# A change to a kernel

A Trainium2 kernel in Tile for eight cores. Each change is traced through the code before it is run; then its result is given, and at the end why.

## The inputs

From the reference program:

~~~python
kernel_name = 'mk_adj_resnorm_d2_adj_r2_33b544'
_drawn_inputs = setup_float32
def setup_float32(seed: int=0):
    np.random.seed(seed)
    _w = jnp.asarray
    def _rec_inputs():
        import jax
        import jax.numpy as jnp
        _gk = jax.random.key(0)
        x = -0.000929 + 1 * jax.random.normal(jax.random.fold_in(_gk, 1), (8192, 128), jnp.float32)
        _a = jax.random.bernoulli(jax.random.fold_in(_gk, 2), 0.000244141, (8192, 8192))
        _a = jnp.logical_or(_a, jnp.swapaxes(_a, -1, -2))
        _a = jnp.logical_or(_a, jnp.eye(8192, dtype=bool))
        _af = _a.astype(jnp.float32)
        _af = _af * jax.random.uniform(jax.random.fold_in(_gk, 3), (8192, 8192), jnp.float32, 0.05, 1)
        adj = _af
        return (x, adj)
    x, adj = _rec_inputs()
    def _L0_gnn_setup():
        import jax, jax.numpy as jnp
        import numpy as np
        N = 4096
        IN_DIM = 128
        OUT_DIM = 128
        key = jax.random.key(0)
        k1, k2, k3, k4 = jax.random.split(key, 4)
        X = jax.random.normal(k1, (N, IN_DIM), dtype=jnp.float32)
        A = jax.random.uniform(k2, (N, N), dtype=jnp.float32)
        limit = float(np.sqrt(6.0 / (IN_DIM + OUT_DIM)))
        W = jax.random.uniform(k3, (OUT_DIM, IN_DIM), dtype=jnp.float32, minval=-limit, maxval=limit)
        b = jnp.zeros((OUT_DIM,), dtype=jnp.float32)
        return {'X': X, 'A': A, 'W': W, 'b': b}
    _L0_gnn_all = _L0_gnn_setup()
    _L0_gnn_in = {k: v for k, v in _L0_gnn_all.items() if k in ('W', 'b')}
    del _L0_gnn_all
    def _L1_gnn_setup():
        import jax, jax.numpy as jnp
        import numpy as np
        N = 8192
        F_IN = 128
        F_OUT = 128
        K = 3
        key = jax.random.key(0)
        k1, k2, k3 = jax.random.split(key, 3)
        x = jax.random.normal(k1, (N, F_IN), dtype=jnp.float32)
        L_tilde = jax.random.normal(k2, (N, N), dtype=jnp.float32) / jnp.sqrt(jnp.float32(N))
        weight = jax.random.normal(k3, (K, F_IN, F_OUT), dtype=jnp.float32) * (1.0 / np.sqrt(F_IN))
        bias = jnp.zeros((F_OUT,), dtype=jnp.float32)
        return {'x': x, 'L_tilde': L_tilde, 'weight': weight, 'bias': bias}
    _L1_gnn_all = _L1_gnn_setup()
    _L1_gnn_in = {k: v for k, v in _L1_gnn_all.items() if k in ('weight', 'bias')}
    del _L1_gnn_all
    return {'x': x, 'adj': adj, 'L0_gnn_W': _L0_gnn_in['W'], 'L0_gnn_b': _L0_gnn_in['b'], 'L1_gnn_weight': _L1_gnn_in['weight'], 'L1_gnn_bias': _L1_gnn_in['bias']}
def setup_float32(seed=0):
    import zlib
    import numpy as np
    out = dict(_drawn_inputs(seed))
    spreads = {'L0_gnn_b': (0.0, 0.1), 'L1_gnn_bias': (0.0, 0.335)}
    factors = {}
    for name, (base, spread) in spreads.items():
        noise = np.random.default_rng([zlib.crc32(name.encode()), seed]).standard_normal(out[name].shape)
        drawn = base * np.exp(spread * noise) if base else spread * noise
        out[name] = jnp.asarray(drawn.astype(out[name].dtype))
    for name, factor in factors.items():
        out[name] = (out[name] * factor).astype(out[name].dtype)
    return out
def setup_inputs():
    return {k: jnp.asarray(v).astype(jnp.bfloat16) for k, v in setup_float32(0).items()}
~~~

## The kernel

This version passes the check below.

~~~python
import concourse.bass as bass
import concourse.tile as tile
from concourse import mybir
BF = mybir.dt.bfloat16
F32 = mybir.dt.float32
AL = mybir.AluOpType
ACTF = mybir.ActivationFunctionType
ENG = mybir.EngineType
ALLC = [list(range(8))]
C8 = ("core_a", "core_b", "hbm")
def input_shard_spec():
    return {"x": (C8, None), "adj": (C8, None)}
def kernel(tc, ins, outs):
    nc = tc.nc
    x, adj = ins["x"], ins["adj"]
    out = outs[0]
    PSUM = bass.MemoryType.PSUM
    adjv = adj[:, :].rearrange("(m h i e) (q k) -> m e h q i k", m=8, h=2, i=32, e=2, q=4, k=2048)
    xv = x[:, :].rearrange("(p r) f -> p (r f)", p=128, r=8)
    outv = out[:, :].rearrange("(c t p e) f -> t p c (e f)", c=8, t=4, p=128, e=2)
    with (
        tc.sbuf_pool(name="keep", bufs=1) as keep,
        tc.sbuf_pool(name="sm", bufs=4) as sm,
        tc.sbuf_pool(name="big", bufs=2) as big,
        tc.tile_pool(name="acc", bufs=5, space=PSUM) as accp,
        tc.tile_pool(name="aux", bufs=3, space=PSUM) as auxp,
        tc.manual_schedule(engines={ENG.PE, ENG.DVE, ENG.Activation, ENG.SP, ENG.Pool}),
    ):
        AT = [keep.tile([128, 32, 128], F32, name=f"at{m}") for m in range(8)]
        ATb = [a[:].bitcast(BF).rearrange("p b (i e) -> p b i e", e=2) for a in AT]
        base = keep.tile([128, 8, 128], F32, name="base")
        P1 = keep.tile([128, 8, 128], F32, name="P1")
        xo = keep.tile([128, 8, 128], BF, name="xo")
        sel = keep.tile([128, 32], F32, name="sel")
        wl0 = keep.tile([128, 128], BF, name="wl0")
        wz = keep.tile([128, 2, 128], BF, name="wz")
        ones = keep.tile([1, 128], BF, name="ones")
        wk = keep.tile([128, 128], BF, name="wk")
        wcat = keep.tile([128, 3, 128], BF, name="wcat")
        b0 = keep.tile([1, 128], BF, name="b0")
        b1 = keep.tile([128, 128], BF, name="b1")
        dinv = keep.tile([128, 8], F32, name="dinv")
        one = keep.tile([128, 1], F32, name="one")
        mhalf = keep.tile([128, 1], F32, name="mhalf")
        eps = keep.tile([128, 1], F32, name="eps")
        def kt(row, a, m):
            return ATb[row][:, 4 * m + 2 * (a // 4) + a % 2, :, (a // 2) % 2]
        def mms(dst, row, ks, src, first, last):
            n = len(ks)
            for i, (a, m) in enumerate(ks):
                nc.tensor.matmul(
                    dst,
                    lhsT=kt(row, a, m),
                    rhs=src(a, m),
                    start=(first and i == 0),
                    stop=(last and i == n - 1),
                    skip_group_check=True,
                )
        def stats(pre):
            st = sm.tile([128, 6], F32, name="st")
            mv = sm.tile([128, 2], F32, name="mv")
            rs = sm.tile([128, 2], F32, name="rs")
            nc.vector.bn_stats(out=st[:], in_=pre)
            nc.vector.bn_aggr(out=mv[:], in_=st[:])
            nc.scalar.activation(rs[:, 0:1], mv[:, 1:2], ACTF.Sqrt, bias=eps[:])
            nc.vector.reciprocal(out=rs[:, 1:2], in_=rs[:, 0:1])
            return mv, rs
        acc = [accp.tile([128, 2, 128], F32, tag="acc", name="acc") for t in range(5)]
        live = {}
        def at(m):
            return acc[(m + 1) // 2][:, (m + 1) % 2, :]
        def b_norm(rows):
            st = sm.tile([128, 2, 6], F32, name="bst")
            mv = sm.tile([128, 2, 2], F32, name="bmv")
            rs = sm.tile([128, 2, 2], F32, name="brs")
            n = len(rows)
            for m in rows:
                nc.vector.scalar_tensor_tensor(
                    out=base[:, m, :], in0=at(m), scalar=dinv[:, m : m + 1], in1=base[:, m, :],
                    op0=AL.mult, op1=AL.add,
                )
            for i, m in enumerate(rows):
                nc.vector.bn_stats(out=st[:, i, :], in_=base[:, m, :])
            for i in range(n):
                nc.vector.bn_aggr(out=mv[:, i, :], in_=st[:, i, :])
            live[rows] = (mv, rs)
        def b_root(rows):
            mv, rs = live[rows]
            n = len(rows)
            nc.scalar.activation(rs[:, 0, 0:n], mv[:, 0:n, 1], ACTF.Sqrt, bias=eps[:])
        def b_turn(rows):
            mv, rs = live[rows]
            n, r0 = len(rows), rows[0]
            nc.vector.reciprocal(out=rs[:, 1, 0:n], in_=rs[:, 0, 0:n])
            x1b = big.tile([128, 2, 128], BF, tag="x1b", name="x1b")
            px = auxp.tile([128, 2, 128], BF, tag="aux", name="px1")
            for i, m in enumerate(rows):
                nc.vector.tensor_scalar(
                    out=x1b[:, i, :], in0=base[:, m, :], scalar1=mv[:, i, 0:1], scalar2=rs[:, 1, i : i + 1],
                    op0=AL.subtract, op1=AL.mult,
                )
            nc.gpsimd.tensor_tensor(
                out=base[:, r0 : r0 + n, :], in0=x1b[:, 0:n], in1=b1[:].unsqueeze(1).to_broadcast([128, n, 128]), op=AL.add
            )
            live[rows] = (x1b, px)
        def b_flip(rows):
            x1b, px = live[rows]
            n = len(rows)
            for i in range(n):
                nc.tensor.transpose(px[:, i, :], x1b[:, i, :], wz[:, 1, :])
            x1T = big.tile([128, 2, 128], BF, tag="x1T", name="x1T")
            nc.scalar.copy(x1T[:, 0:n], px[:, 0:n])
            live[rows] = x1T
        def b_mix(rows):
            x1T = live[rows]
            n = len(rows)
            pa = auxp.tile([128, 2, 2, 128], F32, tag="aux", name="pa")
            pb = auxp.tile([128, 2, 128], F32, tag="aux", name="pb")
            for i in range(n):
                nc.tensor.matmul(
                    pa[:, :, i, :], lhsT=x1T[:, i, :], rhs=wcat[:, 0:2, :], start=(i == 0), stop=(i == n - 1),
                    skip_group_check=True,
                )
            for i in range(n):
                nc.tensor.matmul(
                    pb[:, i, :], lhsT=x1T[:, i, :], rhs=wcat[:, 2, :], start=(i == 0), stop=(i == n - 1),
                    skip_group_check=True,
                )
            live[rows] = (pa, pb)
        def b_send(rows):
            n, r0 = len(rows), rows[0]
            nc.scalar.copy(xo[:, r0 : r0 + n, :], live[rows][0][:, 0, 0:n])
        def b_keep(rows):
            pa, pb = live[rows]
            n, r0 = len(rows), rows[0]
            nc.scalar.copy(P1[:, r0 : r0 + n, :], pa[:, 1, 0:n])
            nc.vector.tensor_tensor(
                out=base[:, r0 : r0 + n, :], in0=pb[:, 0:n], in1=base[:, r0 : r0 + n, :], op=AL.add
            )
        with tc.sbuf_pool(name="ph1", bufs=1) as ph1:
            nat = [ph1.tile([128, 2048], BF, name=f"nat{i}") for i in range(8)]
            YO = [ph1.tile([128, 2, 8, 128], BF, name=f"YO{t}") for t in range(4)]
            Y = [YO[m // 2][:, m % 2] for m in range(8)]
            G = [nat[m // 2][:, 1024 * (m % 2) : 1024 * (m % 2) + 1024].rearrange("p (a f) -> p a f", a=8) for m in range(8)]
            Q = [
                nat[4 + m // 2][:, 1024 * (m % 2) : 1024 * (m % 2) + 1024].rearrange("p (a f) -> p a f", a=8)
                for m in range(8)
            ]
            O = [YO[t][:].rearrange("p b a f -> p (b a f)").rearrange("p (r f) -> p r f", r=8) for t in range(4)]
            junk = P1[:].rearrange("p a f -> p (a f)").bitcast(BF)
            ym = [ph1.tile([128, 128], BF, name=f"ym{m}") for m in range(8)]
            junk2 = ph1.tile([128, 2048], BF, name="junk2")
            z = ph1.tile([128, 8, 128], F32, name="z")
            xin = z[:, 4:8, :].rearrange("p a f -> p (a f)").bitcast(BF)
            nc.scalar.dma_start(out=xin, in_=xv)
            nc.gpsimd.dma_start(out=wl0[:], in_=ins["L0_gnn_W"][:, :])
            nc.gpsimd.dma_start(out=b0[:], in_=ins["L0_gnn_b"][:].rearrange("(o f) -> o f", o=1))
            nc.gpsimd.memset(wz[:, 1, :], 0.0)
            nc.gpsimd.affine_select(
                out=wz[:, 1, :], in_=wz[:, 1, :], compare_op=AL.not_equal, fill=1.0, base=0, pattern=[[-1, 128]], channel_multiplier=1
            )
            nc.vector.memset(one[:], 1.0)
            nc.vector.memset(ones[:], 1.0)
            nc.vector.memset(mhalf[:], -0.5)
            nc.vector.memset(eps[:], 1e-5)
            warm = sm.tile([128, 1], F32, name="warm")
            nc.scalar.activation(warm[:], one[:], ACTF.Sqrt)
            for q in range(4):
                nc.vector.tensor_copy(out=sel[32 * q : 32 * q + 32, :], in_=wz[32 * q : 32 * q + 32, 1, 32 * q : 32 * q + 32])
            def prep_w():
                pw = auxp.tile([128, 128], BF, tag="aux", name="pw")
                nc.tensor.transpose(pw[:], wl0[:], wz[:, 1, :])
                nc.vector.tensor_copy(out=wz[:, 0, :], in_=pw[:])
            def prep_xt(h):
                px = auxp.tile([128, 2, 2, 128], BF, tag="aux", name="px")
                for j in range(4):
                    r = 4 * h + j
                    nc.tensor.transpose(px[:, j // 2, j % 2, :], xin[:, 128 * r : 128 * r + 128], wz[:, 1, :])
                for j in range(2):
                    nc.vector.tensor_copy(
                        out=xo[:].rearrange("f m (h e b d) -> f e (m h) b d", h=2, e=2, b=8, d=4)[:, :, :, :, 2 * h + j],
                        in_=px[:, j].rearrange("f e (m b) -> f e m b", m=16),
                    )
            def prep_z(t):
                pz = auxp.tile([128, 2, 2, 128], F32, tag="aux", name="pz")
                for e in range(2):
                    nc.tensor.matmul(
                        pz[:, e], lhsT=xo[:, 2 * t + e, :], rhs=wz[:], start=(e == 0), stop=False, skip_group_check=True
                    )
                    nc.tensor.matmul(
                        pz[:, e, 1, :], lhsT=ones[:], rhs=b0[:], start=False, stop=(e == 1), skip_group_check=True
                    )
                nc.vector.tensor_copy(out=z[:, 2 * t : 2 * t + 2, :], in_=pz[:, :, 0, :])
                nc.scalar.copy(base[:, 2 * t : 2 * t + 2, :], pz[:, :, 1, :])
            def prep_late():
                w3 = ins["L1_gnn_weight"]
                nc.sync.dma_start(out=wk[:], in_=w3[0, :, :])
                nc.sync.dma_start(out=wcat[:, 0, :], in_=w3[2, :, :])
                nc.sync.dma_start(out=wcat[:, 1, :], in_=w3[1, :, :])
                nc.sync.dma_start(out=b1[:], in_=ins["L1_gnn_bias"][:].rearrange("(o f) -> o f", o=1).to_broadcast([128, 128]))
                nc.gpsimd.tensor_tensor(out=wcat[:, 2, :], in0=wk[:], in1=wcat[:, 0, :], op=AL.subtract)
            def keep_warm(n):
                pf = auxp.tile([128, 4, 128], F32, tag="aux", name="pf")
                for i in range(n):
                    nc.tensor.matmul(pf[:], lhsT=wz[:, 1, :], rhs=xo[:, 0:4, :], start=(i == 0), stop=(i == n - 1))
            ysrc = lambda a, m: Y[m][:, a, :]
            started = set()
            def blk(r, k, h=(0, 1)):
                t = (r + 1) // 2
                ks = [(a, k) for a in range(4 * h[0], 4 * h[-1] + 4)]
                mms(at(r), r, ks, ysrc, first=(t not in started), last=(k == 7 and h[-1] == 1))
                started.add(t)
            def load_and_degree(m):
                D = sm.tile([128, 8], F32, name="D")
                for g in range(4):
                    nt = nat[(4 * m + g) % 8]
                    for h in range(2):
                        ld = nc.sync.dma_start(
                            out=nt[:, 1024 * h : 1024 * h + 1024], in_=adjv[m, g % 2, g // 2][:, :, 1024 * h : 1024 * h + 1024]
                        )
                        loads.append(ld.ins)
                        if len(loads) in GATE:
                            tc.add_manual_dep(
                                ld.ins, yops[GATE[len(loads)]].name,
                                mybir.DependencyInfo(mybir.DependencyClass.Sync, mybir.DependencyReason.DATA),
                                reason="this broadcast goes first",
                            )
                        if len(loads) > AHEAD:
                            tc.add_manual_dep(
                                ld.ins, loads[-1 - AHEAD].name,
                                mybir.DependencyInfo(mybir.DependencyClass.Sync, mybir.DependencyReason.DATA),
                                reason="few loads in flight, so that a broadcast does not queue behind many",
                            )
                    def turn(lo=0, hi=32):
                        nc.vector.transpose(
                            out=AT[m][:, lo:hi, 32 * g : 32 * g + 32].rearrange("p b (h i) -> p b h i", h=2),
                            in_=nt[:].bitcast(F32).rearrange("p (h b i) -> p b h i", h=2, i=16)[:, lo:hi],
                        )
                    def deg_dve(w, col, o=0):
                        nc.vector.tensor_scalar(
                            out=junk2[:, o : o + w], in0=nt[:, 0:w], scalar1=1.0, scalar2=0.0,
                            op0=AL.mult, op1=AL.add, accum_out=D[:, col : col + 1],
                        )
                    def deg_act(o, col):
                        nc.scalar.activation(
                            junk[:, o:2048], nt[:, o:2048], ACTF.Copy, accum_out=D[:, col : col + 1]
                        )
                    if m not in FAST:
                        if g == 3:
                            deg_dve(2048, g)
                        else:
                            deg_act(0, g)
                        turn()
                    else:
                        w = 1024 if g == 3 else 512
                        deg_act(w, 4 + g)
                        deg_dve(w, g, (0, 512, 0, 1024)[g])
                        if g < 3:
                            turn()
                        else:
                            turn(0, 16)
                            turn(16, 32)
                    if m == 0 and g == 0:
                        prep_w()
                    if m == 0 and g == 1:
                        prep_xt(0)
                        prep_xt(1)
                    if m < 4 and g == 2:
                        prep_z(m)
                pd = auxp.tile([128, 1], F32, tag="aux", name="pd")
                for g in range(4):
                    last = m not in FAST
                    nc.tensor.matmul(
                        pd[32 * g : 32 * g + 32, :], lhsT=sel[:], rhs=D[:, g : g + 1], start=True, stop=last,
                        skip_group_check=True,
                    )
                    if not last:
                        nc.tensor.matmul(
                            pd[32 * g : 32 * g + 32, :], lhsT=sel[:], rhs=D[:, g + 4 : g + 5], start=False, stop=True, skip_group_check=True
                        )
                return pd
            def make_y(m, pd):
                dg = sm.tile([128, 4], F32, name="dg")
                di = dinv[:, m : m + 1]
                eng = nc.vector if m in FAST else nc.gpsimd
                if m in FAST:
                    nc.scalar.activation(dg[:, 0:1], pd[:], ACTF.Sqrt, bias=one[:])
                else:
                    nc.scalar.activation(dg[:, 0:1], pd[:], ACTF.Identity, bias=one[:])
                eng.tensor_scalar(
                    out=dg[:, 1:2], in0=dg[:, 0:1], scalar1=0.0, scalar2=dg[:, 0:1], op0=AL.is_equal, op1=AL.add
                )
                eng.tensor_scalar(out=dg[:, 2:3], in0=dg[:, 0:1], scalar1=0.0, scalar2=None, op0=AL.is_gt)
                if m in FAST:
                    rop = nc.vector.reciprocal(out=dg[:, 3:4], in_=dg[:, 1:2])
                else:
                    rop = eng.tensor_tensor(out=dg[:, 3:4], in0=dg[:, 1:2], in1=mhalf[:], op=AL.pow)
                yops.append(rop.ins)
                eng.tensor_scalar(
                    out=ym[m][:], in0=z[:, m, :], scalar1=dg[:, 3:4], scalar2=dg[:, 2:3], op0=AL.mult, op1=AL.mult
                )
                return dg
            def own_part(m, dg):
                nc.gpsimd.tensor_tensor(out=dinv[:, m : m + 1], in0=dg[:, 2:3], in1=dg[:, 3:4], op=AL.mult)
                nc.gpsimd.tensor_scalar(
                    out=z[:, m, :], in0=ym[m][:], scalar1=dinv[:, m : m + 1], scalar2=0.0, op0=AL.mult, op1=AL.add
                )
                nc.gpsimd.tensor_tensor(out=base[:, m, :], in0=z[:, m, :], in1=base[:, m, :], op=AL.add)
            FAST = (5, 6, 7)
            AHEAD = 4
            GATE = {54: 5, 62: 6, 64: 6}
            loads, yops = [], []
            FILL = {3: 6, 4: 6}
            hold = (1, 2, 3, 4, 1, 0, 0)
            todo = []
            with tc.collective(replica_groups=ALLC, shared_outs=Y, sems=8) as cc:
                for m in range(8):
                    if m in FILL:
                        keep_warm(FILL[m])
                    pd = load_and_degree(m)
                    with tc.high_priority():
                        dg = make_y(m, pd)
                        cc.remote_dma_broadcast_einops(
                            Y[m], ym[m][:], remote_sem=cc.sems[m], repeat="R (a p) f -> S (R p) a f", sizes={"p": 16}
                        )
                    cc.wait_inc(cc.sems[m], 16, acquire=[Y[m]])
                    own_part(m, dg)
                    if m == 7:
                        prep_late()
                    if m < 7:
                        todo += [(m, k) for k in range(m)] + [(r, m) for r in range(m + 1)]
                        n = len(todo) - hold[m]
                        for r, k in todo[:n]:
                            blk(r, k)
                        todo = todo[n:]
            gsrc = lambda a, m: G[m][:, a, :]
            qsrc = lambda a, m: Q[m][:, a, :]
            acc2 = [accp.tile([128, 2, 128], F32, tag="acc", name="acc") for t in range(4)]
            al8 = lambda k: [(a, k) for a in range(8)]
            with tc.collective(replica_groups=ALLC, shared_outs=G, sems=8) as cc:
                def send(m):
                    cc.remote_dma_broadcast_einops(
                        G[m], xo[:, m, :], remote_sem=cc.sems[m], repeat="R (a p) f -> S (R p) a f", sizes={"p": 16}
                    )
                    cc.wait_inc(cc.sems[m], 16, acquire=[G[m]])
                def mix_send(rows, after=None):
                    b_mix(rows)
                    b_send(rows)
                    if after:
                        b_root(after)
                    for m in rows:
                        send(m)
                    b_keep(rows)
                def run(n):
                    for i in range(int(2 * n)):
                        blk(*fill.pop(0))
                halves = lambda blocks: [(r, k, (h,)) for r, k in blocks for h in range(2)]
                fill = halves([(7, k) for k in range(5)] + [(0, 7)])
                run(len(fill) / 2)
                fill = halves([(r, 7) for r in range(1, 7)] + [(7, k) for k in range(5, 8)])
                A, B, C, D, E = (0,), (1, 2), (3, 4), (5, 6), (7,)
                b_norm(A)
                b_root(A)
                b_turn(A)
                run(2)
                b_norm(B)
                run(2)
                b_flip(A)
                run(1)
                mix_send(A, B)
                b_turn(B)
                b_norm(C)
                run(2.5)
                b_flip(B)
                run(1.5)
                mix_send(B, C)
                b_turn(C)
                b_norm(D)
                hooks = {
                    2: [(b_flip, C)], 4: [(mix_send, C, D), (b_turn, D), (b_norm, E)], 7: [(b_flip, D)],
                    9: [(mix_send, D, E), (b_turn, E)], 12: [(b_flip, E)], 14: [(mix_send, E)],
                }
                for i in range(32):
                    k, r = divmod(i, 8)
                    mms(acc2[r // 2][:, r % 2, :], r, al8(k), gsrc, first=(k == 0 and r % 2 == 0), last=False)
                    for f, *groups in hooks.get(i, ()):
                        f(*groups)
            with tc.collective(replica_groups=ALLC, shared_outs=Q + O, sems=11) as cc:
                for t in range(4):
                    for r in (2 * t, 2 * t + 1):
                        for k in range(4, 8):
                            mms(acc2[t][:, r % 2, :], r, al8(k), gsrc, first=False, last=(k == 7))
                    qm = big.tile([128, 2, 128], BF, tag="snd", name="qm")
                    nc.vector.scalar_tensor_tensor(
                        out=qm[:], in0=acc2[t][:], scalar=2.0, in1=P1[:, 2 * t : 2 * t + 2, :],
                        op0=AL.mult, op1=AL.add,
                    )
                    for e in range(2):
                        cc.remote_dma_broadcast_einops(
                            Q[2 * t + e], qm[:, e, :], remote_sem=cc.sems[t],
                            repeat="R (a p) f -> S (R p) a f", sizes={"p": 16},
                        )
                    cc.wait_inc(cc.sems[t], 32, acquire=[Q[2 * t], Q[2 * t + 1]])
                a3 = [accp.tile([128, 2, 128], F32, tag="acc", name="acc") for t in range(5)]
                acc3 = [a3[t // 2] if t < 6 else a3[t - 3] for t in range(8)]
                bhl = big.tile([128, 2, 128], BF, tag="bhl", name="bhl")
                nc.gpsimd.tensor_copy(out=bhl[:, 0, :], in_=base[:, 7, :])
                nc.gpsimd.tensor_tensor(out=bhl[:, 1, :], in0=base[:, 7, :], in1=bhl[:, 0, :], op=AL.subtract)
                def mm3(r, k):
                    if r == 7 and k == 0:
                        for i in range(2):
                            nc.tensor.matmul(
                                acc3[7][:, 1, :], lhsT=wz[:, 1, :], rhs=bhl[:, i, :], start=(i == 0), stop=False,
                                skip_group_check=True,
                            )
                    for a in range(8):
                        nc.tensor.matmul(
                            acc3[r][:, r % 2, :], lhsT=kt(r, a, k), rhs=qsrc(a, k),
                            start=(k == 0 and a == 0 and r % 2 == 0), stop=(k == 7 and a == 7),
                            skip_group_check=True,
                        )
                for k in range(4):
                    for r in range(6):
                        mm3(r, k)
                def finish(rows, sem):
                    t, n = rows[0] // 2, len(rows)
                    e0, e1 = rows[0] % 2, rows[-1] % 2 + 1
                    om = big.tile([128, 2, 128], BF, tag="snd", name="om")
                    st = sm.tile([128, 2, 6], F32, name="bst")
                    mv = sm.tile([128, 2, 2], F32, name="bmv")
                    rs = sm.tile([128, 2, 2], F32, name="brs")
                    a = acc3[rows[0]]
                    if rows == [7]:
                        pre = a
                    else:
                        pre = base[:, 2 * t : 2 * t + 2, :]
                        nc.vector.tensor_tensor(out=pre[:, e0:e1, :], in0=a[:, e0:e1, :], in1=pre[:, e0:e1, :], op=AL.add)
                    for i, r in enumerate(rows):
                        nc.vector.bn_stats(out=st[:, i, :], in_=pre[:, r % 2, :])
                    for i in range(n):
                        nc.vector.bn_aggr(out=mv[:, i, :], in_=st[:, i, :])
                    nc.scalar.activation(rs[:, 0, 0:n], mv[:, 0:n, 1], ACTF.Sqrt, bias=eps[:])
                    nc.vector.reciprocal(out=rs[:, 1, 0:n], in_=rs[:, 0, 0:n])
                    for i, r in enumerate(rows):
                        nc.vector.tensor_scalar(
                            out=om[:, r % 2, :], in0=pre[:, r % 2, :], scalar1=mv[:, i, 0:1], scalar2=rs[:, 1, i : i + 1],
                            op0=AL.subtract, op1=AL.mult,
                        )
                    for h in range(2):
                        for r in rows:
                            o = 64 * (r % 2) + 32 * h
                            cc.remote_dma_broadcast_einops(
                                O[t][o : o + 32].rearrange("p r (e f) -> p r e f", e=2), om[64 * h : 64 * h + 64, r % 2, :],
                                remote_sem=cc.sems[sem + h * (n == 1)], repeat="R (e p) f -> S p R e f", sizes={"e": 2},
                            )
                    if n == 2:
                        cc.wait_inc(cc.sems[sem], 64, acquire=[O[t]])
                        nc.sync.dma_start(out=outv[t], in_=O[t])
                    else:
                        for h, q in enumerate((nc.sync, nc.scalar)):
                            part = slice(64 * e0 + 32 * h, 64 * e0 + 32 * h + 32)
                            cc.wait_inc(cc.sems[sem + h], 16, acquire=[O[t][part]])
                            q.dma_start(out=outv[t][part], in_=O[t][part])
                for t in range(3):
                    for r in (2 * t, 2 * t + 1):
                        for k in range(4, 8):
                            mm3(r, k)
                    finish([2 * t, 2 * t + 1], 4 + t)
                for r in (6, 7):
                    for k in range(8):
                        mm3(r, k)
                    finish([r], 7 + 2 * (r - 6))
~~~

## The check

Each version is built for the chip and then run in the instruction-level simulator with its race detector on. The run must end, and the outputs must be finite and agree with the reference within bounds. A version can fail by a data race, a semaphore race, a deadlock, NaN or inf, wrong values, a read of memory that it has not written, or a refusal by the build. The simulator fills memory that was never written with NaN and refuses most reads of bytes that still belong to an earlier tile. Tile gives a tile its slot at its first write; tiles of one tag take their slots in the order in which the code first writes them, while other ready work may be reordered; a deadlock over slots is found when the kernel is built. The race detector takes semaphore waits and drains, with what follows from them, as order. Queue order serves between TensorE's matmuls and transposes, except in the row-tile case below; on another engine it does not order a compute instruction's write after an earlier compute instruction's read, whatever the distance. It also counts as data races, when nothing orders them, two engines on one PSUM bank and 32-partition quadrant, reads included; two matmuls from different row tiles of one tiling mode into one bank and quadrant; and two Pool instructions in which different Q7 cores both read or both write the same 16 partitions, the cores being counted from each operand's start partition. A wait on an engine's compute instruction covers its earlier compute instructions. Most reads of SBUF or PSUM bytes last written under another tensor's name are refused, padding included.

## Change 1, to the kernel above

~~~diff
--- before.py
+++ after.py
@@ -385,7 +385,7 @@
                     mms(acc2[r // 2][:, r % 2, :], r, al8(k), gsrc, first=(k == 0 and r % 2 == 0), last=False)
                     for f, *groups in hooks.get(i, ()):
                         f(*groups)
-            with tc.collective(replica_groups=ALLC, shared_outs=Q + O, sems=11) as cc:
+            with tc.collective(replica_groups=ALLC, shared_outs=Q + O, sems=13) as cc:
                 for t in range(4):
                     for r in (2 * t, 2 * t + 1):
                         for k in range(4, 8):
@@ -449,10 +449,16 @@
                     for h in range(2):
                         for r in rows:
                             o = 64 * (r % 2) + 32 * h
-                            cc.remote_dma_broadcast_einops(
-                                O[t][o : o + 32].rearrange("p r (e f) -> p r e f", e=2), om[64 * h : 64 * h + 64, r % 2, :],
-                                remote_sem=cc.sems[sem + h * (n == 1)], repeat="R (e p) f -> S p R e f", sizes={"e": 2},
-                            )
+                            for e in (0, 1) if r == 7 else ((0, 1),):
+                                src, dst = om[64 * h : 64 * h + 64, r % 2, :], O[t][o : o + 32].rearrange("p r (e f) -> p r e f", e=2)
+                                if r == 7:
+                                    cc.remote_dma_broadcast_einops(
+                                        dst[:, :, e, :], src[32 * e : 32 * e + 32], remote_sem=cc.sems[sem + 2 * h + e], repeat="R p f -> S p R f"
+                                    )
+                                else:
+                                    cc.remote_dma_broadcast_einops(
+                                        dst, src, remote_sem=cc.sems[sem + h * (n == 1)], repeat="R (e p) f -> S p R e f", sizes={"e": 2}
+                                    )
                     if n == 2:
                         cc.wait_inc(cc.sems[sem], 64, acquire=[O[t]])
                         nc.sync.dma_start(out=outv[t], in_=O[t])
~~~

### Trace

1. The diff, hunk by hunk.
- `sems=11` becomes `sems=13` in the last collective (`shared_outs=Q + O`). It touches only the semaphore list, whose legal indices are now 0..12.
- In `finish`, the send loop gains an inner `for e in (0, 1) if r == 7 else ((0, 1),)`. For `r == 7` there are two broadcasts per `h`, with source `om[64*h + 32*e : +32, 1, :]`, destination `dst[:, :, e, :]` of `O[3]` and semaphore `cc.sems[sem + 2 * h + e]`. For other rows the send is as before. No pool, tag or PSUM bank is touched. The lines after the hunk (`cc.wait_inc`, `dma_start`) are context lines and stay as they were.

2. Python form. `for e in (0, 1) if r == 7 else ((0, 1),)` parses as a conditional expression that gives the iterable. For r = 0..6 the single trip binds `e = (0, 1)`, and that branch never uses `e` as an index. The names `src`, `dst` and `e` are local to `finish`; `e0` and `e1` are different names. Nothing else is shadowed.

3. Shapes of the new send. `O[t]` is `[128, 8, 256]`, because 2*8*128 = 2048 = 8*256. For r = 7, h = 0: `o = 64*1 + 0 = 64`, and `O[3][64:96]` rearranged is `[32, 8, 2, 128]`. `dst[:, :, 0, :]` is `[32, 8, 128]`, with source `om[0:32, 1, :]` of `[32, 128]`. The pattern `R p f -> S p R f` gives 32 partitions, 8 senders and 128 values, so the shapes agree. For h = 1, e = 1: source partitions 96..127, destination partitions 96..127, second half of each 256-value row. The original `(e p)` with e = 2 put source partition 32*e + p of the 64-block at `[p, R, e, :]`. The new pair writes the same elements from the same sources. Is any destination element lost or doubled? No: four sends of 32 source rows cover the 128 rows of `om[:, 1, :]` once.

4. Who writes the source? `nc.vector.tensor_scalar(out=om[:, r % 2, :], ...)` writes all 128 partitions of `om[:, 1, :]` before the sends. The operand name is still `om`, and a 32-partition slice is inside it. This closes.

5. Semaphore indices. The calls are `finish([2*t, 2*t+1], 4 + t)`, giving 4, 5 and 6, then `finish([6], 7)` and `finish([7], 9)`. For r = 6, `sem + h * (n == 1)` gives 7 and 8. For r = 7, `sem + 2*h + e` gives 9, 10, 11 and 12. The largest is 12 and the list has 13, so no index is out of range. Is a semaphore shared with an earlier row? `Q` uses 0..3 and rows 0..6 use 4..8, so 9..12 belong to row 7 alone.

6. What one broadcast adds. In the Y phase one broadcast per core goes with `cc.wait_inc(cc.sems[m], 16, ...)`. In the Q phase two broadcasts on one semaphore go with 32. In `finish` with n = 2, two rows times two h is four broadcasts, with 64. So each broadcast, done by all eight cores, adds 16 at a receiver.

7. The increments for row 7 after the change:
- h = 0, e = 0: `sems[9]` reaches 16; bytes `O[3][64:96, :, 0:128]`.
- h = 0, e = 1: `sems[10]` reaches 16; bytes `O[3][64:96, :, 128:256]`.
- h = 1, e = 0: `sems[11]` reaches 16; bytes `O[3][96:128, :, 0:128]`.
- h = 1, e = 1: `sems[12]` reaches 16; bytes `O[3][96:128, :, 128:256]`.

8. The waits for row 7. The unchanged branch runs `for h, q in enumerate((nc.sync, nc.scalar))` with `cc.wait_inc(cc.sems[sem + h], 16, acquire=[O[t][part]])`.
- h = 0: `part = 64..95`, wait on `sems[9]` for 16, then `nc.sync.dma_start(out=outv[3][part], in_=O[3][part])`.
- h = 1: `part = 96..127`, wait on `sems[10]` for 16, then the same on `nc.scalar`.
In the version before, `sem + h` was also what the sends used, so 9 covered all of part 64..95 and 10 all of part 96..127. Now the mapping of the sends is `sem + 2*h + e` and that of the waits is still `sem + h`. Do the two waits both get met? Yes: 9 and 10 each reach 16, so neither wait hangs.

9. Are the read bytes covered? The first output DMA reads all 256 values of each of 8 senders on partitions 64..95. Only the first 128 of each 256 are announced by `sems[9]`. The second half is announced by `sems[10]`, which the h = 0 wait does not name. The second output DMA reads partitions 96..127, all of whose bytes are announced by `sems[11]` and `sems[12]`. No line in the kernel waits on `sems[11]` or `sems[12]`: the only `wait_inc` calls in this collective name `cc.sems[t]`, `cc.sems[sem]` and `cc.sems[sem + h]`, at most index 10.

10. Might something else order them? One candidate is issue order: each core issues (h = 0) before (h = 1), so a later semaphore might be thought to imply an earlier send. That would run the wrong way here, since `sems[10]` precedes 11 and 12 in issue order. The Trainium skill's page on DMA also says completion is not first-in-first-out per issuing engine, and that the ordering an author has is the completion semaphore's full increment. Waiting on 9 or 10 therefore says nothing about the data behind 11 and 12. A second candidate is `acquire=[O[t][part]]`. It ties later readers of `part` to the wait; it cannot make the wait cover increments on other semaphores. A third is an order from the local sends: the writes come from all eight cores, so a core's own program order does not order a peer's remote write. The suspicion stands.

11. What does the unordered read meet? `O[3]` is a view of `YO[3]`, which earlier held `Y[6]` and `Y[7]`. Those bytes were written and carry the same tensor name, so the read is not one of unwritten memory or of another tile. It would see either old Y values or the new output. The remote write and the output DMA's read touch the same SBUF bytes with nothing between them, which is a data race in the detector, whichever value is returned.

12. Semaphore side. Is any wait met by different increments? `sems[9]` and `sems[10]` each get 16 from one kind of broadcast, and the wait asks for the full 16, so there is no ambiguity. `sems[11]` and `sems[12]` are incremented and never waited on, so how they are cleared at exit could matter. Those lines are not printed, and that point comes after the output DMA has been issued.

13. Remaining places. Row 6 keeps semaphores 7 and 8 with waits 7 and 8; rows 0..5 keep 64 on one semaphore. SBUF does not grow. TensorE and PSUM use do not change.

14. Weighing. The certain fault is that the scalar-queue store of `O[3][96:128]` has no wait on semaphores 11 and 12, with the sync-queue store of `O[3][64:96]` missing half of its data's semaphore as well. This holds on every schedule, since no wait on 11 or 12 exists. Stale output values would be a consequence of it, and a complaint about the unwaited semaphores would come later or from unseen builder lines. The forecast is a data race on `O[3]` between remote broadcast writes and the output DMA reads.

Verdict before the run: it fails with a data race (chance of passing: 3 in 100).

### Result

The version failed with a data race.

~~~text
concourse.bass_interp.WorkerRaceCondition: Worker process crashed during simulation: 1 (exit code 1), 5 (exit code 1), 6 (exit code 1), 7 (exit code 1), 8 (exit code 1)
Worker 1 raised bass_rust.RaceCondition: Multi-core race on YO3_153: prior op issued by core 0, current op issued by core 0 (detected on core 0)
READ(YO3_153) without proper synchronization with prior op WRITE(YO3_153) that updates collective_10_88 to 2, but this READ only waited on collective_10_88 >= 0. The current op is SDMA packets on HWDGE queue of SP (qSPDynamicHW) engines 0,1,2,3,4,5,6,7,8,9,10,11,12,13,14,15 (#72 on engine 0).
Prior Instruction I-2343 :  PL RemoteDMABroadcastHostgenTriggerAnt wait:S[DMAHOSTGEN2_88]>=160 out=[dt.bfloat16@YO3_153_set+131200:[[2048, 32], [256, 8], [1, 128]]] in=[dt.bfloat16@om_2333_set+8320:[[256, 32], [1, 128]]] contiguous_bytes=256 remote_sem=111 remote_sem_name=collective_10_88 local_sem_update=SyncUpdate(sync_type='semaphore', id=136, ant_name='DMAHOSTGEN2_88', update_mode='sem-add-imm', update_value=16, update_reg=None) src_stride_d=0 src_stride_i=262144 src_stride_j=0 dst_stride_s=512 dst_stride_i=262144 dst_stride_j=0 dim_i=32 dim_j=1 dst_shared=False cce=0 cce_dtype=0 replica_g [cut]
Current Instruction I-2347 :  SP DMACopy wait:S[DMAHW3_88]>=144 out=[dt.bfloat16@out_set+114688:[[256, 32], [131072, 8], [1, 256]]] in=[dt.bfloat16@YO3_153_set+131072:[[2048, 32], [256, 8], [1, 256]]] queue=qSPDynamicHW mode=Copy oob_is_err=True cce_op=AluOpType.bypass single_packet=False ant_dge_precooked=True  update:S[DMAHW3_88]+=16 layer=timed_kernel
Prior Instruction Traceback:
File "kernel.py", line 478, in kernel
finish([r], 7 + 2 * (r - 6))
File "kernel.py", line 455, in finish
cc.remote_dma_broadcast_einops(
~~~

## Trying a fix

Step 9 found it. The prior write at `YO3_153` offset 131200 is partition 64, element 128: `h = 0`, `e = 1`, on `collective_10_88`. The SP read starts at 131072 with that semaphore at 0. Both parts need waits numbered like the sends, `sem + 2 * h + e`.

~~~diff
--- before.py
+++ after.py
@@ -466,5 +466,9 @@
                         for h, q in enumerate((nc.sync, nc.scalar)):
                             part = slice(64 * e0 + 32 * h, 64 * e0 + 32 * h + 32)
-                            cc.wait_inc(cc.sems[sem + h], 16, acquire=[O[t][part]])
+                            if rows == [7]:
+                                for e in range(2):
+                                    cc.wait_inc(cc.sems[sem + 2 * h + e], 16, acquire=[O[t][part][:, :, 128 * e : 128 * e + 128]])
+                            else:
+                                cc.wait_inc(cc.sems[sem + h], 16, acquire=[O[t][part]])
                             q.dma_start(out=outv[t][part], in_=O[t][part])
                 for t in range(3):
~~~

Semaphores 9 to 12 are each announced once at 16, over exactly the half that their broadcasts write, so each store of row 7 depends on two counts. Row 6 keeps 7 and 8. The new risk is that `acquire=` takes interleaved column slices badly, or that the stores' two semaphore dependencies are not both kept. `Y[m]` and `O[t][part]` are already sliced views there, so this weighs little. Chance of passing: 88 in 100.

The patched version passed the check.

The run confirms that four counts, each acquired over the half it announces, order both stores of row 7; the patched version was not run on a chip. It cures the fault and keeps all four sends and their semaphores. Each store still needs both halves, so neither half is stored earlier. The cause says "with that semaphore at 0"; the message says only that the read waited for >= 0, so no count of it was awaited.

## Why change 1 failed

The deciding rule, settled from the tools' source, is that `cc.wait_inc` makes this core's later accesses of the acquired buffer wait for the count it names, and for no other. Before the change, one broadcast per `h` signalled `sem + h`, the semaphore its reader awaits. After it, the broadcast `h = 0`, `e = 1` signals semaphore 10, which the unchanged `wait_inc` acquires over partitions 96..127 only, so the sync-queue store of 64..95 waits for 9 alone. A chip would be harmed too: the Trainium skill's DMA page gives only the full completion count as order, so the store could read stale bytes.

The trace in hindsight. The forecast was right, by the real cause; steps 7 to 9 decided it, and they hold. Step 14 put the scalar-queue store first; the message names the sync-queue store, which the same step also lists. The scalar-queue store's fault, semaphores 11 and 12 never waited on, did not show in a message of its own; the patched version waits on both and passed, but no run tested that part alone. Step 12's doubt about how unawaited semaphores are cleared at exit stays open: every announced count is waited for at the end of a Tile kernel, but 11 and 12 were never announced by a `cc.wait_inc` in the failing version.

To carry over. When a broadcast is split over more semaphores, list for each later read or write the bytes it touches and the semaphore that the send of each part signals, and check that a wait acquiring those bytes names every one of them, or that something else orders the access after that count.
